# A change to a kernel

A Trainium2 kernel in raw Bass. Each change is traced through the code before it is run; then its result is given, and at the end why.

## The inputs

From the reference program:

~~~python
kernel_name = 'mk_adj_ffn_d1_adj_r2_6c1e4a'
~~~

The reference program's inputs, by name, type and shape:

~~~text
x: float32 [2048, 512]
adj: float32 [2048, 2048]
L0_gnn_W_seq: float32 [512, 512]
L0_gnn_a1: float32 [32]
L0_gnn_a2: float32 [32]
L0_gnn_W_out: float32 [512, 512]
L0_gnn_b_out: float32 [512]
L0_ffn_g1: float32 [512]
L0_ffn_w_qkv: float32 [512, 1536]
L0_ffn_w_o: float32 [512, 512]
L0_ffn_g2: float32 [512]
L0_ffn_w_router: float32 [512, 8]
L0_ffn_w1: float32 [8, 512, 1024]
L0_ffn_w2: float32 [8, 1024, 512]
~~~

## The kernel

This version passes the check below. Parts that the changes do not touch are left out, as marked.

~~~python
from contextlib import ExitStack
import concourse.bass as bass
import numpy as np
from concourse import mybir
F32 = mybir.dt.float32
F32R = mybir.dt.float32r
BF16 = mybir.dt.bfloat16
I32 = mybir.dt.int32
U32 = mybir.dt.uint32
ALU = mybir.AluOpType
ACT = mybir.ActivationFunctionType
AX = mybir.AxisListType.X
ds = bass.ds
P = 128
N, D = 2048, 512
T = N // P
KD = D // P
H, DH = 16, 32
LN_EPS, RMS_EPS = 1e-5, 1e-6
ALPHA = 0.2
BANK = 512
# ... lines 22 to 29 left out
    def sb(self, name, shape, dt=F32):
        return self.ctx.enter_context(self.nc.sbuf_tensor(f"{self.name}_{name}", shape, dt))
# ... lines 32 to 35 left out
        self.eng, self.sem, self.n = eng, sem, 0
# ... lines 37 to 43 left out
def stage_sequence(nc, sem, keep, x, adj, w_seq, a1, a2):
    seq, adjT, s1, s2 = keep["seq"], keep["adjT"], keep["s1"], keep["s2"]
    with Stage(nc, "a") as st:
        X = keep["V"]
        xT = st.sb("xT", [P, KD, N])
# ... lines 49 to 58 left out
        ps_t = [st.ps(f"t{i}", [P, BANK]) for i in range(2)]
        ps_s = [st.ps(f"s{i}", [P, BANK]) for i in range(2)]
# ... lines 61 to 71 left out
        ident, ident_b = keep["ident"], keep["ident_b"]
        consts = keep["consts_ready"]
        with nc.Block() as block:
# ... lines 75 to 153 left out
            def _(pe):
# ... lines 155 to 164 left out
                def turn(t):
                    r = t % 2
                    pe.wait_ge(adj_ready[r], t // 2 + 1)
                    if t >= 2:
                        pe.wait_ge(stored[r], t // 2)
                    for j in range(T):
                        mm = pe.transpose(ps_a[r][:, j * P:(j + 1) * P], adj_b[r][:, j * P:(j + 1) * P], ident_b[:, :])
                    mm.then_inc(turned[r], 1)
# ... lines 173 to 192 left out
def stage_factors(nc, sem, keep, uac_dram):
    s1, s2, ident = keep["s1"], keep["s2"], keep["ident"]
    fB, fD, bias, Dp = (keep[n] for n in ("B", "D", "bias", "Dp"))
    with Stage(nc, "f") as st:
# ... lines 197 to 204 left out
        rows = st.sb("rows", [P, 6, P])
# ... lines 206 to 271 left out
def stage_masks(nc, sem, keep, uac_dram, near_dram):
# ... lines 273 to 275 left out
    with Stage(nc, "m") as st:
# ... lines 277 to 280 left out
        R = work[:, :].rearrange("p (t c) -> p t c", t=T)
        U, V = st.sb("U", [P, BANK]), work[:, 0:BANK]
# ... lines 283 to 295 left out
        setup, link = sem("m_setup"), sem("m_link")
# ... lines 297 to 308 left out
        with nc.Block() as block:
# ... lines 310 to 326 left out
            def _(sp):
                def row(n, h):
# ... lines 329 to 381 left out
            def _(dve):
# ... lines 383 to 432 left out
                def near_scale(c):
# ... lines 434 to 436 left out
                    cut = slice(c * BANK, (c + 1) * BANK)
# ... lines 438 to 469 left out
            def _(pe):
# ... lines 471 to 489 left out
                for h in range(H):
# ... lines 491 to 497 left out
                    for j in range(T):
                        n = h * T + j
                        first, last = j == 0, j == T - 1
# ... lines 501 to 521 left out
def stage_gnn_output(nc, sem, keep, x, w_out, b_out, g1, xe_dram):
    hT, X1, xgT, mv, rstd, ident = (keep[n] for n in ("hT", "X1", "xgT", "mv", "rstd", "ident"))
    with Stage(nc, "o") as st:
# ... lines 525 to 534 left out
        ps_t = [st.ps(f"t{i}", [P, BANK]) for i in range(2)]
        ps_s = [st.ps(f"s{i}", [P, BANK]) for i in range(2)]
# ... lines 537 to 539 left out
        ve_ready, sd_ready, y_ready, ms_ready, xg_ready, t_full, t_ready = (
# ... lines 541 to 633 left out
EXPERTS, FFN, TOP, CAP = 8, 1024, 2, 640
ROWS = 3 * DH
NC = N // BANK
def stage_qkv(nc, sem, keep, w_qkv, cos, sin, parts_dram):
    xgT, V = keep["xgT"], keep["V"]
    with Stage(nc, "q") as st:
# ... lines 640 to 643 left out
        turn = [st.sb(f"turn{i}", [P, BANK]) for i in range(2)]
# ... lines 645 to 651 left out
        sent = [sem(f"q_sent{i}") for i in range(2)]
        jobs = [(m, g, c) for m in range(2) for g in range(KD) for c in range(NC)]
        with nc.Block() as block:
            @block.sync
            def _(sp):
# ... lines 657 to 661 left out
                for n, (m, g, c) in enumerate(jobs):
                    sp.wait_ge(parts_ready, n + 1)
                    for z, part in enumerate((hi, lo)):
                        sp.dma_start(parts_dram[2 * m + z, g * P:(g + 1) * P, c * BANK:(c + 1) * BANK],
                                     part[n % 2][:, :].bitcast(F32)).then_inc(sent[n % 2], 16)
                for r in range(2):
                    sp.wait_ge(sent[r], 32 * len(jobs) // 2)
# ... lines 669 to 691 left out
            def _(act):
                for t in range(T):
                    act.wait_ge(full, t + 1)
                    act.activation(V[:, t, :], ps[t % 4][:, :], ACT.Copy).then_inc(v_done, 1)
                for n in range(len(jobs)):
# ... lines 697 to 700 left out
                    act.activation(raw[n % 2][:, :], ps[n % 4][:, :], ACT.Copy).then_inc(raw_ready, 1)
# ... lines 702 to 711 left out
            def _(dve):
                lk = Link(dve, link)
                dve.wait_ge(t_in, 32)
                for n, (m, g, c) in enumerate(jobs):
# ... lines 716 to 721 left out
                    if n >= 2:
                        dve.wait_ge(sent[r], 32 * (n // 2))
                    lk(dve.tensor_copy(hi[r][:, :], swap[r][:, :]))
                    dve.tensor_tensor(lo[r][:, :], swap[r][:, :], hi[r][:, :].bitcast(F32), ALU.subtract).then_inc(parts_ready, 1)
def stage_attention(nc, sem, keep, parts_dram, o_dram):
    V, ident, ident_b = keep["V"], keep["ident"], keep["ident_b"]
    SCALE = float(DH) ** -0.5
    BIG = -1e30
    QUADS, G = H // 4, 4
    STEPS = [(c, kt, max(0, kt - 4 * c) * P) for c in range(NC) for kt in range(4 * c + 4)]
    NS = len(STEPS)
    BEGIN = {c: min(s for s in range(NS) if STEPS[s][0] == c) for c in range(NC)}
    END = {c: max(s for s in range(NS) if STEPS[s][0] == c) for c in range(NC)}
# ... lines 735 to 741 stand in the diff
            mine.insert(LATE, ("turn", c - 1))
        ENTRIES += mine
    ENTRIES.append(("turn", NC - 1))
    NE = len(ENTRIES)
    LAST_OF = {c: max(i for i, (kind, p) in enumerate(ENTRIES) if kind == "piece" and p[1] // 4 == c) for c in range(NC)}
    FIRST_OF = {c: min(i for i, (kind, p) in enumerate(ENTRIES) if kind == "piece" and p[1] // 4 == c) for c in range(NC)}
    HALF = NS // 2
    def even(s, s0, s1, n0, n1):
        return n0 + (n1 - n0) * (s + 1 - s0) // (s1 - s0)
    AHEAD = 16 + 1 + 32 + 1 + 32
# ... lines 752 to 758 stand in the diff
        return even(min(s, HALF), 0, HALF + 1, AHEAD, NE)
    def next_until(q, s):
# ... lines 761 to 775 stand in the diff
        triq, trik = st.sb("triq", [P, P], BF16), st.sb("trik", [P, P], BF16)
        rm = st.sb("rm", [P, G, T, NC])
        m = st.sb("m", [P, G, 4])
        mT = st.sb("mT", [4 * G, P], F32R)
        out = [st.sb(f"out{i}", [P, BANK]) for i in range(2)]
        den = [st.sb(f"den{i}", [P, BANK]) for i in range(2)]
        ps_s = st.ps("s", [P, G, BANK])
        ps_o, ps_d = st.ps("o", [P, BANK]), st.ps("d", [P, BANK])
# ... lines 784 to 789 stand in the diff
        exp_done = [sem(f"t_exp{z}") for z in range(2)]
        summed = [sem(f"t_summed{z}") for z in range(2)]
        pv_done, den_done, o_copied, d_copied, entry_full, entry_read, m_ready, mT_ready, setup, link = (
            sem("t_" + n) for n in ("pv", "dend", "o_copied", "d_copied", "ef", "er", "m_ready", "mTr", "setup", "link"))
        o_sent = [sem(f"t_o_sent{i}") for i in range(2)]
        d_sent = [sem(f"t_d_sent{i}") for i in range(2)]
# ... lines 796 to 826 stand in the diff
                    cut = slice(c * BANK, (c + 1) * BANK)
                    sp.wait_ge(o_copied, u + 1)
                    for h in range(G):
                        row = (q * G + h) * OUT
                        sp.dma_start(o_dram[row:row + DH, cut], out[u % 2][h * DH:(h + 1) * DH, :]).then_inc(o_sent[u % 2], 16)
                    sp.wait_ge(d_copied, u + 1)
# ... lines 833 to 844 stand in the diff
                        load_q(q + 1, 0)
                    store(q, 0)
                    maxima(q, 2)
                    if more:
                        load_q(q + 1, 1)
                    store(q, 1)
                    maxima(q, 3)
                    if more:
                        load_q(q + 1, 2)
                    store(q, 2)
                    if more:
                        maxima(q + 1, 0)
                        maxima(q + 1, 1)
                        load_q(q + 1, 3)
                    if q + 2 < QUADS:
                        load_k(q + 2)
                    store(q, 3)
                for i in range(2):
                    sp.wait_ge(o_sent[i], 64 * QUADS * NC // 2)
                    sp.wait_ge(d_sent[i], 64 * QUADS * NC // 2)
            @block.gpsimd
            def _(pool):
# ... lines 867 to 877 stand in the diff
                    if k >= 1:
                        pool.wait_ge(den_done, k)
                    for z in range(2):
                        pool.wait_ge(exp_done[z], a + 2)
                        two = slice(2 * z, 2 * z + 2)
                        if wide < off:
                            pool.tensor_copy(total[:, two, wide:off], E[a % 3][:, two, wide:off]).then_inc(summed[z], 1)
                        pool.tensor_tensor(total[:, two, off:BANK], E[a % 3][:, two, off:BANK],
                                           E[(a + 1) % 3][:, two, off:BANK], ALU.add).then_inc(summed[z], 1)
            def denominators_out(act, u):
                q, c = divmod(u, NC)
                act.wait_ge(den_done, (q * NS + END[c] + 1) // 2)
                if u >= 2:
                    act.wait_ge(d_sent[u % 2], 64 * (u // 2))
                act.activation(den[u % 2][:, :], ps_d[:, :], ACT.Copy).then_inc(d_copied, 1)
            @block.scalar
            def _(act):
                for n in range(QUADS * NS):
                    q, s = divmod(n, NS)
                    c, kt, off = STEPS[s]
                    for z in range(2):
# ... lines 899 to 902 left out
                        two = slice(2 * z, 2 * z + 2)
                        act.activation(E[n % 3][:, two, off:BANK], ps_s[:, two, off:BANK], ACT.Exp,
                                       scale=SCALE).then_inc(exp_done[z], 1)
                    if n >= 3 and (n - 3) % NS in END.values():
                        u = (n - 3) // NS * NC + STEPS[(n - 3) % NS][0]
                        denominators_out(act, u)
                denominators_out(act, QUADS * NC - 1)
# ... lines 910 to 918 stand in the diff
                    dve.wait_ge(pv_done, q * NS + END[c] + 1)
                    if u >= 2:
                        dve.wait_ge(o_sent[u % 2], 64 * (u // 2))
                    dve.tensor_copy(out[u % 2][:, :], ps_o[:, :]).then_inc(o_copied, 1)
                def entry(q, i):
                    kind, what = ENTRIES[i]
                    dve.wait_ge(entry_full, q * NE + i + 1)
                    if kind == "turn":
                        c = what
                        u = q * NC + c
                        if u >= 1:
                            dve.wait_ge(m_in[(u - 1) % NC], 64 * ((u - 1) // NC + 1))
                        lk(dve.tensor_copy(mT[:, :], ps_m[i % 2][0:4 * G, 0:P]))
                        dve.sem_inc(mT_ready, 1)
                        dve.sem_inc(entry_read, 1)
                        return
                    h, t, ch, w = what
                    dve.tensor_reduce(rm[:, h, t, ch:ch + 1], ps_m[i % 2][:, 0:w], AX, ALU.max).then_inc(entry_read, 1)
                    c = t // 4
                    if i == LAST_OF[c]:
                        dve.wait_ge(entry_read, q * NE + i + 1)
                        lk(dve.tensor_reduce(m[:, :, :], rm[:, :, 4 * c:4 * c + 4, 0:c + 1], AX, ALU.max))
                        lk(dve.tensor_scalar(m[:, :, :], m[:, :, :], -1.0, None, ALU.mult))
                        dve.sem_inc(m_ready, 1)
                own, coming = START, 0
                for i in range(START):
                    entry(0, i)
                for q in range(QUADS):
                    for s in range(NS):
                        upto, later = own_until(q, s), next_until(q, s)
                        first = (upto - own + later - coming + 1) // 2
                        done = 0
                        for g in range(2):
                            while own < upto and (g == 1 or done < first):
                                entry(q, own)
                                own += 1
                                done += 1
                            while coming < later and (g == 1 or done < first):
                                entry(q + 1, coming)
                                coming += 1
                                done += 1
                            if g == 0 and s in END.values():
                                copy(q, STEPS[s][0])
                    own, coming = coming, 0
            @block.tensor
            def _(pe):
                def entry(q, i):
                    kind, what = ENTRIES[i]
                    n = q * NE + i
                    if kind == "turn":
                        pe.wait_ge(m_ready, q * NC + what + 1)
                        if n >= 2:
                            pe.wait_ge(entry_read, n - 1)
                        pe.transpose(ps_m[i % 2][0:4 * G, 0:P], m[:, :, :].rearrange("p h t -> p (h t)"),
                                     ident[:, :]).then_inc(entry_full, 1)
                        return
# ... lines 975 to 990 stand in the diff
                def scores(n, z):
                    q, s = divmod(n, NS)
# ... lines 993 to 1004 stand in the diff
                def values(n):
                    q, s = divmod(n, NS)
                    c, kt, off = STEPS[s]
                    if kt == 0 and n:
                        pe.wait_ge(o_copied, q * NC + c)
                    for z in range(2):
                        pe.wait_ge(exp_done[z], n + 1)
                    for h in range(G):
                        mm = pe.matmul(ps_o[h * DH:(h + 1) * DH, off:BANK], V[:, kt, (q * G + h) * DH:(q * G + h + 1) * DH],
                                       E[n % 3][:, h, off:BANK], start=(kt == 0), stop=(kt == 4 * c + 3))
                    mm.then_inc(pv_done, 1)
                def denominators(k):
                    q, s = divmod(2 * k, NS)
                    c, kt, off = STEPS[s]
                    last = kt == 4 * c + 2
                    if kt == 0 and k:
                        pe.wait_ge(d_copied, q * NC + c)
                    for z in range(2):
                        pe.wait_ge(summed[z], SUMS[k + 1])
                    for h in range(G):
# ... lines 1025 to 1031 stand in the diff
                for z in range(2):
                    scores(0, z)
                for q in range(QUADS):
# ... lines 1035 to 1050 stand in the diff
                                done += 1
                            while coming < later and done < goal:
# ... lines 1053 to 1058 stand in the diff
    X1, Z, mv, rstd, prob, ident = (keep[n] for n in ("X1", "Z", "mv", "rstd", "prob", "ident"))
    with Stage(nc, "r") as st:
        W, Wr = st.sb("w", [P, KD, D]), st.sb("wr", [P, KD, EXPERTS])
        oT = st.sb("oT", [P, KD, N])
        share = st.sb("share", [P, H * N // P])
        by = [st.sb(f"by{c}", [P, KD, BANK]) for c in range(2)]
# ... lines 1065 to 1072 left out
        ps_t = [st.ps(f"t{i}", [P, BANK]) for i in range(2)]
        ps_l = st.ps("l", [P, BANK])
        o_in = [sem(f"r_o_in{c}") for c in range(NC)]
        by_in = [sem(f"r_by_in{c}") for c in range(2)]
        den_in, share_ready, share_out, o_ready = (sem("r_" + n) for n in ("den_in", "share", "share_out", "o_ready"))
        w_in, link, full, y_ready, ms_ready, ve_ready, sd_ready, z_ready, zT_full, zT_ready = (
            sem("r_" + n) for n in ("w_in", "link", "full", "y", "ms", "ve", "sd", "z", "zTf", "zTr"))
        lg_full, res_ready, res_out, shifted, exp_done = (sem("r_" + n) for n in ("lg", "res", "res_out", "shift", "exp"))
        with nc.Block() as block:
            @block.sync
            def _(sp):
                ov = o_dram.rearrange("(h d) n -> h d n", d=DH + 1)
                sp.dma_start(share[:, :], ov[:, DH, :].rearrange("h (b q) -> h b q", b=P // H)).then_inc(den_in, 16)
                ok = ov.rearrange("(k g) d n -> g d k n", k=KD)
                for c in range(NC):
                    for g in range(P // DH):
                        sp.dma_start(oT[g * DH:(g + 1) * DH, :, c * BANK:(c + 1) * BANK],
                                     ok[g, 0:DH, :, c * BANK:(c + 1) * BANK]).then_inc(o_in[c], 16)
# ... lines 1091 to 1099 left out
            def _(pool):
# ... lines 1101 to 1104 left out
                for c in range(NC):
                    if c >= 2:
                        pool.wait_ge(o_ready, c - 1)
                    for g in range(P // DH):
                        pool.dma_start(by[c % 2][g * DH:(g + 1) * DH, :, :],
                                       rv[g, :, c * BANK:(c + 1) * BANK].partition_broadcast(DH)).then_inc(by_in[c % 2], 16)
                for t in range(T):
                    pool.wait_ge(y_ready, t + 1)
                    pool.tensor_tensor(X1[:, t, :], X1[:, t, :], Z[:, t, :], ALU.add).then_inc(res_ready, 1)
            @block.tensor
            def _(pe):
                pe.wait_ge(w_in, 48)
                for t in range(T):
                    if t % 4 == 0:
                        pe.wait_ge(o_ready, t // 4 + 1)
                    if t >= 4:
                        pe.wait_ge(y_ready, t - 3)
# ... lines 1122 to 1142 left out
            def _(act):
                for t in range(T):
                    act.wait_ge(y_ready, t + 1)
# ... lines 1146 to 1150 left out
                for t in range(T):
# ... lines 1152 to 1154 left out
                    act.activation(zT[t % 2][:, :, :], ps_t[t % 2][:, :].rearrange("p (k q) -> p k q", q=P),
                                   ACT.Copy).then_inc(zT_ready, 1)
# ... lines 1157 to 1159 left out
            def _(dve):
# ... lines 1161 to 1163 left out
                for t in range(T):
                    if t % 4 == 0:
# ... lines 1166 to 1168 left out
                        part = oT[:, :, c * BANK:(c + 1) * BANK]
# ... lines 1170 to 1194 left out
def stage_slots(nc, sem, keep, xe_dram):
    Z, prob, gate, place = (keep[n] for n in ("Z", "prob", "gate", "place"))
    E = EXPERTS
    with Stage(nc, "s") as st:
# ... lines 1199 to 1201 left out
        rank, G, sel, over, tie, tmp, slot = (st.sb(n, [P, T, E]) for n in ("rank", "G", "sel", "over", "tie", "tmp", "slot"))
# ... lines 1203 to 1206 left out
        first = st.sb("first", [P, E])
        onesb, before = st.sb("onesb", [P, P], BF16), st.sb("before", [P, P], BF16)
# ... lines 1209 to 1214 left out
        setup, link, hit_ready, counted, kept_ready, placed, index_ready, scattered = (
# ... lines 1216 to 1218 left out
        with nc.Block() as block:
            @block.gpsimd
            def _(pool):
# ... lines 1222 to 1227 left out
                pool.affine_select(out=lower[:, :, :], in_=lower[:, :, :], compare_op=ALU.is_gt, fill=0.0,
                                   base=0, pattern=[[1, E], [-1, E]], channel_multiplier=0).then_inc(setup, 1)
                pool.affine_select(out=before[:, :], in_=before[:, :], compare_op=ALU.is_gt, fill=0.0,
                                   base=0, pattern=[[1, P]], channel_multiplier=-1).then_inc(setup, 1)
# ... lines 1232 to 1239 left out
            def _(dve):
                lk = Link(dve, link)
                dve.wait_ge(setup, 5 + E)
# ... lines 1243 to 1296 left out
            def _(pe):
                pe.wait_ge(setup, 5 + E)
# ... lines 1299 to 1310 left out
ST = CAP // P
HC = CAP // 2
def stage_experts(nc, sem, keep, w1, w2, xe_dram, ye_dram):
    ident = keep["ident"]
    with Stage(nc, "e") as st:
# ... lines 1316 to 1318 left out
        xe = st.sb("xe", [P, ST, D])
        xT = [st.sb(f"xT{n}", [P, KD, CAP], F32R) for n in ("h", "l")]
        hT = [st.sb(f"hT{n}", [P, FK, CAP], F32R) for n in ("h", "l")]
        ye = [st.sb(f"ye{i}", [P, D]) for i in range(2)]
        ps_h = [st.ps(f"h{i}", [P, BANK]) for i in range(4)]
        ps_t = [st.ps(f"t{i}", [P, BANK]) for i in range(2)]
        ps_y = [st.ps(f"y{i}", [P, BANK]) for i in range(2)]
        w1_in, w2_in, xe_in = sem("e_w1_in"), sem("e_w2_in"), sem("e_xe_in")
        w1_high, w1_ready, w2_high, w2_ready = (sem("e_" + n) for n in ("w1h", "w1r", "w2h", "w2r"))
        w1_used, w2_used = sem("e_w1_used"), sem("e_w2_used")
        x_full, x_high, x_ready = sem("e_xf"), sem("e_xh"), sem("e_xr")
        h_full, h_high, h_ready = sem("e_hf"), sem("e_hh"), sem("e_hr")
        y_full, y_ready = sem("e_yf"), sem("e_yr")
# ... lines 1332 to 1337 stand in the diff
            @block.sync
            def _(sp):
                def load(e, first=False):
                    if not first:
                        sp.wait_ge(w1_ready, e * 4)
                    sp.dma_start(w1r[:, :, :], w1[ds(e, 1), :, :].rearrange("e (k p) f -> p (e k) f", p=P)).then_inc(w1_in, 16)
                    if not first:
                        sp.wait_ge(x_full, e * ST)
                    sp.dma_start(xe[:, :, :], xe_dram[ds(e * CAP, CAP), :].rearrange("(s p) d -> p s d", p=P)).then_inc(xe_in, 16)
                    if not first:
# ... lines 1348 to 1358 stand in the diff
                        pool.wait_ge(y_sent[s % 2], e * (16 * (3 if s % 2 == 0 else 2)) + 16 * (s // 2 + 1))
            def split_plan(eng, which, e, n, high):
                raw, parts, cut, arrived, used, hs, rs = (
                    (w1r, w1s, w1c, w1_in, w1_used, w1_high, w1_ready) if which == 1 else
                    (w2r, w2s, w2c, w2_in, w2_used, w2_high, w2_ready))
                if high:
                    if n == 0:
                        eng.wait_ge(arrived, e * 16 + 16)
                        eng.wait_ge(used, e + 1)
                    eng.activation(cut(parts[0], n), cut(raw, n), ACT.Copy).then_inc(hs, 1)
                else:
                    eng.wait_ge(hs, e * 4 + n + 1)
                    eng.tensor_tensor(cut(parts[1], n), cut(raw, n), cut(parts[0], n).bitcast(F32),
# ... lines 1372 to 1384 stand in the diff
                            split_plan(act, 2, e, n // 4, True)
# ... lines 1386 to 1407 stand in the diff
                            split_plan(dve, 2, e, n // 4, False)
                        dve.wait_ge(h_high, e * HN + n + 1)
                        f, half = n // 2, n % 2
# ... lines 1411 to 1449 stand in the diff
                            pe.wait_ge(x_ready, e * ST + ST)
# ... lines 1451 to 1457 stand in the diff
                            for wp, xp in PARTS:
                                mm = pe.matmul(ps_h[n % 4][:, 0:HC], w1s[wp][:, k, f * P:(f + 1) * P],
                                               xT[xp][:, k, half * HC:(half + 1) * HC],
                                               start=(m == 0), stop=(m == 3 * KD - 1))
                                m += 1
# ... lines 1463 to 1475 stand in the diff
                            for wp, hp in PARTS:
                                mm = pe.matmul(ps_y[s % 2][:, :], hT[hp][:, f, s * P:(s + 1) * P], w2s[wp][:, f, :],
# ... lines 1478 to 1495 stand in the diff
    with Stage(nc, "c") as st:
        base = st.sb("base", [P, T, D])
        part = [[st.sb(f"part{i}{c}", [P, D]) for c in range(TOP)] for i in range(R)]
        base_in = [sem(f"c_base_in{i}") for i in range(4)]
        got = [sem(f"c_got{i}") for i in range(R)]
        link, used, done, sent = (sem("c_" + n) for n in ("link", "used", "done", "sent"))
        rv = res_dram.rearrange("(t p) d -> p t d", p=P)
        ov = out.rearrange("(t p) d -> p t d", p=P)
        with nc.Block() as block:
            @block.sync
            def _(sp):
                for c in range(4):
                    sp.dma_start(base[:, 4 * c:4 * c + 4, :], rv[:, 4 * c:4 * c + 4, :]).then_inc(base_in[c], 16)
                for t in range(0, T, 2):
                    sp.wait_ge(done, t + 2)
                    sp.dma_start(ov[:, t:t + 2, :], base[:, t:t + 2, :]).then_inc(sent, 16)
                sp.wait_ge(sent, 16 * T // 2)
            @block.gpsimd
            def _(pool):
                for t in range(T):
                    if t >= R:
                        pool.wait_ge(used, t - R + 1)
                    for c in range(TOP):
                        pool.indirect_dma_start(out=part[t % R][c][:, :], out_offset=None, in_=ye_dram,
                                                in_offset=bass.IndirectOffsetOnAxis(ap=place[:, c, t:t + 1], axis=0),
                                                bounds_check=EXPERTS * CAP - 1, oob_is_err=False).then_inc(got[t % R], 16)
            @block.vector
            def _(dve):
                lk = Link(dve, link)
                for t in range(T):
# ... lines 1526 to 1532 left out
                    dve.sem_inc(done, 1)
# ... lines 1534 to 1540 left out
def program(nc, ins, outs, scratch, upto=99):
    sems = {}
    ctx = ExitStack()
    with ctx:
        def sem(name):
            if name not in sems:
                sems[name] = nc.alloc_semaphore(name=name)
            return sems[name]
        def recycle():
            nc.clear_and_free_semaphores(list(sems.values()))
# ... lines 1551 to 1553 left out
        with Stage(nc, "all") as whole:
            keep["ident"], keep["ident_b"] = whole.sb("ident", [P, P]), whole.sb("ident_b", [P, P], BF16)
            keep["prob"] = whole.sb("prob", [P, T, EXPERTS])
            keep["gate"], keep["place"] = whole.sb("gate", [P, TOP, T]), whole.sb("place", [P, TOP, T], U32)
            with Stage(nc, "k") as k:
                rows = k.sb("rows", [P, T * D])
# ... lines 1560 to 1585 left out
                stage_slots(nc, sem, keep, scratch["xe"])
            stage_experts(nc, sem, keep, ins["L0_ffn_w1"], ins["L0_ffn_w2"], scratch["xe"], scratch["ye"])
            stage_combine(nc, sem, keep, scratch["res"], scratch["ye"], outs[0])
# ... lines 1589 to 1605 left out
~~~

## The check

Each version is built for the chip and then run in the instruction-level simulator with its race detector on. The run must end, and the outputs must be finite and agree with the reference within bounds. A version can fail by a data race, a semaphore race, a deadlock, NaN or inf, wrong values, a read of memory that it has not written, or a refusal by the build. The simulator fills memory that was never written with NaN and refuses most reads of bytes that still belong to an earlier tile.

## Change 1, to the kernel above

~~~diff
--- before.py
+++ after.py
@@ -735,7 +735,7 @@
     def pieces(c):
         return [(h, t, ch, BANK if ch < t // 4 else (t % 4 + 1) * P)
                 for h in range(G) for t in range(4 * c, 4 * c + 4) for ch in range(c + 1)]
-    ENTRIES, LATE = [], 4
+    ENTRIES, LATE = [], 3
     for c in range(NC):
         mine = [("piece", p) for p in pieces(c)]
         if c:
@@ -752,7 +752,7 @@
     def own_until(q, s):
         if q == 0:
             if s < 2:
-                return even(s, 0, 2, 33, 49)
+                return even(s, 0, 2, START, 49)
             if s < 9:
                 return even(s, 2, 9, 49, 98)
             return even(min(s, HALF), 9, HALF + 1, 98, NE)
@@ -761,15 +761,15 @@
         if q == QUADS - 1 or s <= HALF:
             return 0
         return even(s, HALF + 1, NS, 0, AHEAD)
-    START = 33
+    START = 28
     SUMS = [0]
     for k in range(QUADS * NS // 2):
         SUMS.append(SUMS[k] + (2 if STEPS[2 * k % NS][2] < STEPS[(2 * k + 1) % NS][2] else 1))
     K1 = ROWS + 1
     OUT = DH + 1
     with Stage(nc, "t") as st:
-        Q = [st.sb(f"Q{h}", [P, N], F32R) for h in range(G)]
-        K = [[st.sb(f"K{r}{h}", [P, N], F32R) for h in range(G)] for r in range(2)]
+        Q = st.sb("Q", [P, G, N], F32R)
+        K = [st.sb(f"K{r}", [P, G, N], F32R) for r in range(2)]
         E = [st.sb(f"E{i}", [P, G, BANK]) for i in range(3)]
         total = st.sb("total", [P, G, BANK])
         ones = st.sb("ones", [P, DH])
@@ -784,6 +784,7 @@
         ps_m = [st.ps(f"m{i}", [P, BANK]) for i in range(2)]
         k_first = [sem(f"t_k_first{c}") for c in range(NC)]
         k_in = [sem(f"t_k_in{r}") for r in range(2)]
+        k_ones = [sem(f"t_k_ones{r}") for r in range(2)]
         q_in = [sem(f"t_q_in{c}") for c in range(NC)]
         m_in = [sem(f"t_m_in{c}") for c in range(NC)]
         s_full = [sem(f"t_s_full{z}") for z in range(2)]
@@ -796,31 +797,27 @@
         with nc.Block() as block:
             @block.sync
             def _(sp):
-                def rows(q, h, order):
-                    row = (q * G + h) * DH
-                    return [(b, parts_dram[part, row:row + DH, :]) for b, part in enumerate(order)]
+                def rows(q, part, cut=slice(0, N)):
+                    return parts_dram[part, q * G * DH:(q + 1) * G * DH, cut].rearrange("(g d) n -> d g n", g=G)
                 def load_k(q):
                     if q >= 2:
                         sp.wait_ge(s_full[1], (q - 1) * NS)
-                    for h in range(G):
-                        for b, src in rows(q, h, (2, 3, 2)):
-                            sp.dma_start(K[q % 2][h][b * DH:(b + 1) * DH, :].bitcast(F32), src).then_inc(k_in[q % 2], 16)
+                    for b, part in enumerate((2, 3, 2)):
+                        sp.dma_start(K[q % 2][b * DH:(b + 1) * DH, :, :].bitcast(F32), rows(q, part)).then_inc(k_in[q % 2], 16)
                 def load_k_first(c):
                     cut = slice(c * BANK, (c + 1) * BANK)
-                    for h in range(G):
-                        for b, src in rows(0, h, (2, 3, 2)):
-                            sp.dma_start(K[0][h][b * DH:(b + 1) * DH, cut].bitcast(F32), src[:, cut]).then_inc(k_first[c], 16)
+                    for b, part in enumerate((2, 3, 2)):
+                        sp.dma_start(K[0][b * DH:(b + 1) * DH, :, cut].bitcast(F32), rows(0, part, cut)).then_inc(k_first[c], 16)
                 def load_q(q, c):
                     if q >= 1:
                         sp.wait_ge(s_full[1], (q - 1) * NS + END[c] + 1)
                     cut = slice(c * BANK, (c + 1) * BANK)
-                    for h in range(G):
-                        for b, src in rows(q, h, (0, 0, 1)):
-                            sp.dma_start(Q[h][b * DH:(b + 1) * DH, cut].bitcast(F32), src[:, cut]).then_inc(q_in[c], 16)
+                    for b, part in enumerate((0, 0, 1)):
+                        sp.dma_start(Q[b * DH:(b + 1) * DH, :, cut].bitcast(F32), rows(q, part, cut)).then_inc(q_in[c], 16)
                 def maxima(q, c):
                     sp.wait_ge(mT_ready, q * NC + c + 1)
                     for h in range(G):
-                        sp.dma_start(Q[h][ROWS:K1, c * BANK:(c + 1) * BANK].bitcast(F32).rearrange("p (t q) -> p t q", t=4),
+                        sp.dma_start(Q[ROWS:K1, h, c * BANK:(c + 1) * BANK].bitcast(F32).rearrange("p (t q) -> p t q", t=4),
                                      mT[4 * h:4 * h + 4, :].bitcast(F32)).then_inc(m_in[c], 16)
                 def store(q, c):
                     u = q * NC + c
@@ -833,12 +830,15 @@
                     for h in range(G):
                         row = (q * G + h) * OUT + DH
                         sp.dma_start(o_dram[row:row + 1, cut], den[u % 2][h * DH:h * DH + 1, :]).then_inc(d_sent[u % 2], 16)
-                for c in range(NC):
+                for c in range(2):
                     load_q(0, c)
                     load_k_first(c)
                 maxima(0, 0)
+                for c in range(2, NC):
+                    load_q(0, c)
+                    load_k_first(c)
+                maxima(0, 1)
                 load_k(1)
-                maxima(0, 1)
                 for q in range(QUADS):
                     more = q + 1 < QUADS
                     if more:
@@ -867,11 +867,15 @@
                 pool.memset(triq[:, :], 0.0).then_inc(setup, 1)
                 pool.memset(trik[:, :], 0.0).then_inc(setup, 1)
                 pool.memset(ones[:, :], 1.0).then_inc(setup, 1)
-                pool.wait_ge(setup, 3 + 2 * G)
+                pool.wait_ge(setup, 3)
                 pool.affine_select(out=triq[:, :], in_=triq[:, :], compare_op=ALU.is_ge, fill=BIG,
                                    base=0, pattern=[[-1, P]], channel_multiplier=1).then_inc(setup, 1)
                 pool.affine_select(out=trik[:, :], in_=trik[:, :], compare_op=ALU.is_ge, fill=BIG,
                                    base=0, pattern=[[1, P]], channel_multiplier=-1).then_inc(setup, 1)
+                pool.wait_ge(setup, 5)
+                for r in range(2):
+                    pool.memset(K[r][ROWS:K1, :, :].bitcast(F32), 1.0).then_inc(k_ones[r], 1)
+                    pool.wait_ge(k_ones[r], 1)
                 for k in range(QUADS * NS // 2):
                     a = 2 * k
                     wide, off = STEPS[a % NS][2], STEPS[(a + 1) % NS][2]
@@ -910,9 +914,6 @@
             @block.vector
             def _(dve):
                 lk = Link(dve, link)
-                for r in range(2):
-                    for h in range(G):
-                        dve.memset(K[r][h][ROWS:K1, :].bitcast(F32), 1.0).then_inc(setup, 1)
                 lk(dve.memset(rm[:, :, :, :], -3e38))
                 def copy(q, c):
                     u = q * NC + c
@@ -975,16 +976,16 @@
                     h, t, ch, w = what
                     c = t // 4
                     if i == FIRST_OF[c]:
-                        pe.wait_ge(q_in[c], 192 * (q + 1))
+                        pe.wait_ge(q_in[c], 48 * (q + 1))
                         if q == 0:
-                            pe.wait_ge(k_first[c], 192)
+                            pe.wait_ge(k_first[c], 48)
                         elif c == 0:
-                            pe.wait_ge(k_in[q % 2], 192 * ((q + 1) // 2))
+                            pe.wait_ge(k_in[q % 2], 48 * ((q + 1) // 2))
                     if n >= 2:
                         pe.wait_ge(entry_read, n - 1)
                     diag = ch == c
-                    mm = pe.matmul(ps_m[i % 2][:, 0:w], Q[h][0:ROWS, t * P:(t + 1) * P],
-                                   K[q % 2][h][0:ROWS, ch * BANK:ch * BANK + w], start=True, stop=not diag)
+                    mm = pe.matmul(ps_m[i % 2][:, 0:w], Q[0:ROWS, h, t * P:(t + 1) * P],
+                                   K[q % 2][0:ROWS, h, ch * BANK:ch * BANK + w], start=True, stop=not diag)
                     if diag:
                         mm = pe.matmul(ps_m[i % 2][:, w - P:w], ident_b[:, :], triq[:, :], start=False, stop=True)
                     mm.then_inc(entry_full, 1)
@@ -993,12 +994,14 @@
                     c, kt, off = STEPS[s]
                     if s == BEGIN[c] and z == 0:
                         pe.wait_ge(m_in[c], 64 * (q + 1))
+                        if c == 0 and q < 2:
+                            pe.wait_ge(k_ones[q], 1)
                     if n >= 1:
                         pe.wait_ge(exp_done[z], n)
                     diag = kt >= 4 * c
                     for h in (2 * z, 2 * z + 1):
-                        mm = pe.matmul(ps_s[:, h, off:BANK], K[q % 2][h][0:K1, kt * P:(kt + 1) * P],
-                                       Q[h][0:K1, c * BANK + off:(c + 1) * BANK], start=True, stop=not diag)
+                        mm = pe.matmul(ps_s[:, h, off:BANK], K[q % 2][0:K1, h, kt * P:(kt + 1) * P],
+                                       Q[0:K1, h, c * BANK + off:(c + 1) * BANK], start=True, stop=not diag)
                         if diag:
                             mm = pe.matmul(ps_s[:, h, off:off + P], ident_b[:, :], trik[:, :], start=False, stop=True)
                     mm.then_inc(s_full[z], 1)
@@ -1025,7 +1028,7 @@
                         mm = pe.matmul(ps_d[h * DH:(h + 1) * DH, off:BANK], ones[:, :], total[:, h, off:BANK],
                                        start=(kt == 0), stop=last)
                     mm.then_inc(den_done, 1)
-                pe.wait_ge(setup, 5 + 2 * G)
+                pe.wait_ge(setup, 5)
                 own, coming = START, 0
                 for i in range(START):
                     entry(0, i)
@@ -1035,16 +1038,10 @@
                     for s in range(NS):
                         n = q * NS + s
                         upto, later = own_until(q, s), next_until(q, s)
-                        first = (upto - own + later - coming + 1) // 2
                         done = 0
-                        for g in range(4):
-                            if g < 2 and n + 1 < QUADS * NS:
-                                scores(n + 1, g)
-                            if g == 2:
-                                if n >= 2 and n % 2 == 0:
-                                    denominators(n // 2 - 1)
-                                values(n)
-                            goal = (first // 2, first, first, upto - own + later - coming + done)[g]
+                        whole = upto - own + later - coming
+                        for g in range(3):
+                            goal = ((whole + 3) // 4, (whole + 1) // 2, whole)[g]
                             while own < upto and done < goal:
                                 entry(q, own)
                                 own += 1
@@ -1053,6 +1050,11 @@
                                 entry(q + 1, coming)
                                 coming += 1
                                 done += 1
+                            if g < 2 and n + 1 < QUADS * NS:
+                                scores(n + 1, g)
+                        if n >= 2 and n % 2 == 0:
+                            denominators(n // 2 - 1)
+                        values(n)
                     own, coming = coming, 0
                 denominators(QUADS * NS // 2 - 1)
 def stage_router(nc, sem, keep, w_o, g2, w_router, o_dram, rec_dram, res_dram):
@@ -1332,6 +1334,7 @@
         y_sent = [sem(f"e_ys{i}") for i in range(2)]
         PARTS = ((0, 0), (0, 1), (1, 0))
         HN = 2 * FK
+        BEHIND = {0: (0, 1), 1: (2,), 2: (3,), 3: (4,), 4: ()}
         w1c = lambda a, n: a[:, n, :]
         w2c = lambda a, n: a[:, 2 * n:2 * n + 2, :]
         with nc.Block() as block:
@@ -1348,11 +1351,11 @@
                         sp.wait_ge(w2_ready, e * 4)
                     sp.dma_start(w2r[:, :, :], w2[ds(e, 1), :, :].rearrange("e (f p) d -> p (e f) d", p=P)).then_inc(w2_in, 16)
                 load(0, first=True)
-                with sp.Fori(1, EXPERTS) as e:
+                for e in range(1, EXPERTS):
                     load(e)
             @block.gpsimd
             def _(pool):
-                with pool.Fori(0, EXPERTS) as e:
+                for e in range(EXPERTS):
                     for s in range(ST):
                         pool.wait_ge(y_ready, e * ST + s + 1)
                         pool.dma_start(ye_dram[ds(e * CAP + s * P, P), :], ye[s % 2][:, :]).then_inc(y_sent[s % 2], 16)
@@ -1372,13 +1375,15 @@
                                       ALU.subtract).then_inc(rs, 1)
             @block.scalar
             def _(act):
+                def tokens(e, s):
+                    act.wait_ge(x_full, e * ST + s + 1)
+                    act.activation(xT[0][:, :, s * P:(s + 1) * P],
+                                   ps_t[s % 2][:, :].rearrange("p (k q) -> p k q", q=P), ACT.Copy).then_inc(x_high, 1)
                 def inputs(e):
-                    for n in range(4):
-                        split_plan(act, 1, e, n, True)
                     for s in range(ST):
-                        act.wait_ge(x_full, e * ST + s + 1)
-                        act.activation(xT[0][:, :, s * P:(s + 1) * P],
-                                       ps_t[s % 2][:, :].rearrange("p (k q) -> p k q", q=P), ACT.Copy).then_inc(x_high, 1)
+                        if s < 4:
+                            split_plan(act, 1, e, s, True)
+                        tokens(e, s)
                 def hidden(e):
                     for n in range(HN):
                         if n % 4 == 0:
@@ -1386,22 +1391,17 @@
                         act.wait_ge(h_full, e * HN + n + 1)
                         f, half = n // 2, n % 2
                         act.activation(hT[0][:, f, half * HC:(half + 1) * HC], ps_h[n % 4][:, 0:HC], ACT.Relu).then_inc(h_high, 1)
-                inputs(0)
-                with act.Fori(0, EXPERTS - 1) as e:
+                for e in range(EXPERTS):
+                    inputs(e)
                     hidden(e)
-                    inputs(e + 1)
-                hidden(EXPERTS - 1)
             @block.vector
             def _(dve):
-                def inputs(e):
-                    for n in range(4):
-                        split_plan(dve, 1, e, n, False)
-                    for s in range(ST):
-                        dve.wait_ge(x_high, e * ST + s + 1)
-                        cut = xT[0][:, :, s * P:(s + 1) * P]
-                        dve.tensor_tensor(xT[1][:, :, s * P:(s + 1) * P],
-                                          ps_t[s % 2][:, :].rearrange("p (k q) -> p k q", q=P), cut.bitcast(F32),
-                                          ALU.subtract).then_inc(x_ready, 1)
+                def tokens(e, s):
+                    dve.wait_ge(x_high, e * ST + s + 1)
+                    cut = xT[0][:, :, s * P:(s + 1) * P]
+                    dve.tensor_tensor(xT[1][:, :, s * P:(s + 1) * P],
+                                      ps_t[s % 2][:, :].rearrange("p (k q) -> p k q", q=P), cut.bitcast(F32),
+                                      ALU.subtract).then_inc(x_ready, 1)
                 def hidden(e):
                     for n in range(HN):
                         if n % 4 == 0:
@@ -1411,39 +1411,38 @@
                         cut = slice(half * HC, (half + 1) * HC)
                         dve.scalar_tensor_tensor(hT[1][:, f, cut], ps_h[n % 4][:, 0:HC], 0.0,
                                                  hT[0][:, f, cut].bitcast(F32), ALU.max, ALU.subtract).then_inc(h_ready, 1)
-                def outputs(e, first=False):
+                def output(e, s):
+                    dve.wait_ge(y_full, e * ST + s + 1)
+                    sent = e * (16 * (3 if s % 2 == 0 else 2)) + 16 * (s // 2)
+                    if sent:
+                        dve.wait_ge(y_sent[s % 2], sent)
+                    dve.tensor_copy(ye[s % 2][:, :], ps_y[s % 2][:, :]).then_inc(y_ready, 1)
+                for s in range(ST):
+                    if s < 4:
+                        split_plan(dve, 1, 0, s, False)
+                    tokens(0, s)
+                for e in range(EXPERTS):
+                    hidden(e)
                     for s in range(ST):
-                        dve.wait_ge(y_full, e * ST + s + 1)
-                        if s >= 2:
-                            dve.wait_ge(y_sent[s % 2], e * (16 * (3 if s % 2 == 0 else 2)) + 16 * (s // 2))
-                        elif not first:
-                            dve.wait_ge(y_sent[s % 2], e * (16 * (3 if s % 2 == 0 else 2)))
-                        dve.tensor_copy(ye[s % 2][:, :], ps_y[s % 2][:, :]).then_inc(y_ready, 1)
-                inputs(0)
-                hidden(0)
-                inputs(1)
-                outputs(0, first=True)
-                with dve.Fori(1, EXPERTS - 1) as e:
-                    hidden(e)
-                    inputs(e + 1)
-                    outputs(e)
-                hidden(EXPERTS - 1)
-                outputs(EXPERTS - 1)
+                        if e + 1 < EXPERTS and s < 4:
+                            split_plan(dve, 1, e + 1, s, False)
+                        output(e, s)
+                        if e + 1 < EXPERTS:
+                            for n in BEHIND[s]:
+                                tokens(e + 1, n)
             @block.tensor
             def _(pe):
                 pe.sem_inc(w1_used, 1)
                 pe.sem_inc(w2_used, 1)
-                def turn(e, first=False):
-                    pe.wait_ge(xe_in, e * 16 + 16)
-                    for s in range(ST):
-                        if s >= 2:
-                            pe.wait_ge(x_ready, e * ST + s - 1)
-                        elif not first:
-                            pe.wait_ge(x_ready, e * ST)
-                        for k in range(KD):
-                            mm = pe.transpose(ps_t[s % 2][:, k * P:(k + 1) * P], xe[:, s, k * P:(k + 1) * P], ident[:, :])
-                        mm.then_inc(x_full, 1)
-                def hidden(e, first=False):
+                def turn(e, s):
+                    if s == 0:
+                        pe.wait_ge(xe_in, e * 16 + 16)
+                    if e * ST + s >= 2:
+                        pe.wait_ge(x_ready, e * ST + s - 1 if s >= 2 else e * ST)
+                    for k in range(KD):
+                        mm = pe.transpose(ps_t[s % 2][:, k * P:(k + 1) * P], xe[:, s, k * P:(k + 1) * P], ident[:, :])
+                    mm.then_inc(x_full, 1)
+                def hidden(e):
                     for n in range(HN):
                         f, half = n // 2, n % 2
                         if n == 0:
@@ -1451,7 +1450,7 @@
                             pe.wait_ge(w1_ready, e * 4 + 4)
                         if n >= 4:
                             pe.wait_ge(h_ready, e * HN + n - 3)
-                        elif not first:
+                        elif e:
                             pe.wait_ge(h_ready, e * HN)
                         m = 0
                         for k in range(KD):
@@ -1463,13 +1462,13 @@
                         mm.then_inc(h_full, 1)
                     pe.wait_ge(h_full, e * HN + HN)
                     pe.sem_inc(w1_used, 1)
-                def outputs(e, first=False):
+                def outputs(e):
                     pe.wait_ge(h_ready, e * HN + HN)
                     pe.wait_ge(w2_ready, e * 4 + 4)
                     for s in range(ST):
                         if s >= 2:
                             pe.wait_ge(y_ready, e * ST + s - 1)
-                        elif not first:
+                        elif e:
                             pe.wait_ge(y_ready, e * ST)
                         m = 0
                         for f in range(FK):
@@ -1478,18 +1477,16 @@
                                                start=(m == 0), stop=(m == 3 * FK - 1))
                                 m += 1
                         mm.then_inc(y_full, 1)
+                        if e + 1 < EXPERTS:
+                            for n in BEHIND[s]:
+                                turn(e + 1, n)
                     pe.wait_ge(y_full, e * ST + ST)
                     pe.sem_inc(w2_used, 1)
-                turn(0, first=True)
-                hidden(0, first=True)
-                turn(1)
-                outputs(0, first=True)
-                with pe.Fori(1, EXPERTS - 1) as e:
+                for s in range(ST):
+                    turn(0, s)
+                for e in range(EXPERTS):
                     hidden(e)
-                    turn(e + 1)
                     outputs(e)
-                hidden(EXPERTS - 1)
-                outputs(EXPERTS - 1)
 def stage_combine(nc, sem, keep, res_dram, ye_dram, out):
     gate, place = keep["gate"], keep["place"]
     R = 4
~~~

### Trace

1. The hunks in order.
   - ENTRIES: `LATE` 4 to 3, `START` 33 to 28.
   - Q and K: four [P, N] tiles each become one [P, G, N] tile.
   - New semaphores `k_ones[r]`. The loads become 3 DMAs per block with rearranged DRAM rows, and the waits drop from 192 to 48. SP start order changes.
   - Pool takes over the memset of K row 96, DVE loses it, and the `setup` waits become 3 and 5.
   - PE `scores` waits on `k_ones`. The PE step loop is reordered: entries, scores, then `denominators`, then `values`.
   - Experts: Fori loops become Python loops, and token splits and turns interleave through `BEHIND`.

2. Entry indices. The c=0 group has 16 pieces (0..15). The c=1 group has 32 pieces plus turn 0 at index 16+3 = 19, covering 16..48. The c=2 group starts at 49 with turn 1 at 52 and ends at 97. The c=3 group starts at 98 with turn 2 at 101, and turn 3 is 163. NE = 164. Is turn 0 inside the prologue? `START` = 28 is above 19, so `maxima(0, 0)` can be met. It needs only the c=0 and c=1 loads, and both are issued before it.

3. Are the turns early enough for `scores`? `own_until(0, s)` gives 38, 49 for s = 0, 1. For s = 2, 3 it gives 49+49*1//7 = 56 and 63. It reaches 98 at s=8, 103 at s=9 and 164 at s=20. Turn 1 (52) is done in s=2, and `scores(4)` comes in s=3. Turn 2 (101) is done in s=9, before `scores(12)` in s=11. Turn 3 is done by s=20, before `scores(24)` in s=23. For later q, 82+82*6//21 = 105 at s=5 passes 101. The turn indices close.

4. Q and K loads. `rows` picks 128 DRAM rows and views them as d g n, which is [32, 4, cut]. The destination `Q[b * DH:(b + 1) * DH, :, cut]` is also [32, 4, 512], and its partition comes from dim 0. Three DMAs of 16 give 48 per c, so `48 * (q + 1)` is the full count. For `k_in[q % 2]`, q=1 gives 48, q=2 gives 48*(3//2) = 48 on r=0, and q=3 gives 96. They agree. Head h occupies rows q*128+h*32, the same as the old `(q * G + h) * DH`. The byte total is the same as before.

5. Row 96. Pool writes `K[r][ROWS:K1, :, :]` with 1.0 and increments `k_ones[r]`. PE waits `k_ones[q]` for q = 0 and 1 at c=0, before the first `scores` of each. The maxima pieces read only `0:ROWS`, so they do not touch that row. Partition 96 is disjoint from the load rows 0..95. `setup` now gets 3 memsets and 2 selects, and PE waits 5. This closes.

6. PE step order against DVE. The old PE loop put `values(n)` at g == 2, with goals (first//2, first, first, all), so only `first` entries came before it. The new loop uses `goal = ((whole + 3) // 4, (whole + 1) // 2, whole)[g]` and calls `values(n)` after all three trips. All entries of step s therefore precede `values(n)`. The DVE loop is not changed: it computes `first`, does that many in g=0, and then runs `if g == 0 and s in END.values(): copy(q, STEPS[s][0])`. `copy` begins with `dve.wait_ge(pv_done, q * NS + END[c] + 1)`. Can PE finish the rest of the entries while DVE is parked in that wait? PE holds two `ps_m` buffers, guarded by `pe.wait_ge(entry_read, n - 1)`.

7. First trips by hand at q=0.
   - s=0: entries 28..37 on both engines, then `values(0)`. 0 is not an END, so DVE does not wait for it.
   - s=1: 38..48. s=2: 49..55, with turn 1 at 52. DVE's turn 1 waits `m_in[0]` at 64, which `maxima(0, 0)` supplies. No block.
   - s=3 = END[0], since c=0 has kt 0..3. `own` = 56, `upto` = 63, `later` = `coming` = 0, so `whole` = 7 and DVE's `first` = (7+1)//2 = 4.
   - DVE reads 56, 57, 58 and 59. `entry_read` has then received 60 increments (entries 0..59, one each). DVE next enters `copy(0, 0)` and waits `pv_done` >= 4.
   - PE, g=0: goal (7+3)//4 = 2, entries 56 and 57, then `scores(4, 0)`. g=1: goal 4, entries 58 and 59, then `scores(4, 1)`. g=2: goal 7, entries 60, 61 and 62.
   - Entry 60 waits `entry_read` >= 59 and passes. Entry 61 waits 60 and passes. Entry 62 waits 61, and the value stays at 60.

8. Can anything else supply that 61st increment? `entry_read` is raised only in DVE's `entry`, once per piece or turn. Entry 60 is DVE's g=1 work, placed after `copy`. `pv_done` is raised only in `values`, and `values(3)` stands after entry 62 in PE's stream, so `pv_done` is 3. `scores(4, *)` needs `m_in[1]`, issued by `maxima(0, 1)` after turn 1, so PE does reach entry 62. PE waits for DVE and DVE waits for PE. The counts are fixed, so timing does not matter.

9. Would the old loop have escaped this? It issued `values(3)` after 4 entries, and DVE then copied and read on. The constants of the passing code agree with that order. At later END steps the remainder can be small: for s=11, even(11) = 98+66*3//12 = 114 against 109 at s=10 (98+66*2//12), so `whole` = 5, `first` = 3 and 2 remain, which passes. Step 3 is the one that closes the cycle.

10. Remaining places, briefly. In the experts, `BEHIND` covers turns 0..4 in order on both PE and DVE. PE's turn(e+1, 0) waits `x_ready` e*5+5, already met before `hidden(e)`. Turn(e+1, 2) after output 1 waits `x_ready` for token 0, which DVE performs after output 0. Turn 3 needs token 1, also after output 0. The y_sent counts keep 3 and 2 stores of 16 per expert. Nothing fails earlier, and this stage comes after attention.

11. Weighing. The loads, the counts, row 96 and the turn placement close. The wait cycle at q=0, s=3 is certain on every schedule and lies in attention, ahead of the expert changes. No earlier race or refusal was found. The forecast is a hang, with PE at entry 62 on `entry_read` >= 61 and DVE in `copy(0, 0)` on `pv_done` >= 4.

Verdict before the run: it deadlocks (chance of passing: 3 in 100).

### Result

The version deadlocked.

~~~text
DeadlockException: Deadlock detected!
simulate(): machine quiescent with 19 timeline(s) still parked — deadlock:
  core 0 I-15575: parked on SemWait { wait: SyncWait { sync_type: semaphore, id: 156, ant_name: Some("t_o_copied"), wait_mode: sem_ge_imm, wait_value: Some(1), wait_reg: None }, receive_overhead_ns: 0 }
  core 0 I-15891: parked on SemWait { wait: SyncWait { sync_type: semaphore, id: 155, ant_name: Some("t_dend"), wait_mode: sem_ge_imm, wait_value: Some(2), wait_reg: None }, receive_overhead_ns: 8 }
  core 0 I-16372: parked on SemWait { wait: SyncWait { sync_type: semaphore, id: 148, ant_name: Some("t_s_full0"), wait_mode: sem_ge_imm, wait_value: Some(6), wait_reg: None }, receive_overhead_ns: 4 }
  core 0 I-17800: parked on SemWait { wait: SyncWait { sync_type: semaphore, id: 154, ant_name: Some("t_pv"), wait_mode: sem_ge_imm, wait_value: Some(4), wait_reg: None }, receive_overhead_ns: 7 }
[cut]
~~~

## Trying a fix

Steps 6 to 8 found it: `t_pv` at 4 is DVE in `copy(0, 0)`; `t_o_copied` at 1 fits SP's `store(0, 0)` downstream; PE's own line is cut. The copy must follow all entries of its step, as `values(n)` now does; mending DVE keeps PE's new order.

~~~diff
--- before.py
+++ after.py
@@ -959,5 +959,5 @@
                                 coming += 1
                                 done += 1
-                            if g == 0 and s in END.values():
+                            if g == 1 and s in END.values():
                                 copy(q, STEPS[s][0])
                     own, coming = coming, 0
~~~

At step 3 DVE now reads entries 56 to 62, so PE passes entry 62 and issues `values(3)` before `copy(0, 0)` needs it. `values(4)` still waits for `o_copied` at 1. At the END steps 3, 11, 23 and 39 no turn waits on a store that the later copy holds back. The main risk is a race or count in the reworked loads or experts that the hang hid; their printed counts close. Chance of passing: 87 in 100.

The patched version passed the check.

The pass confirms that the cycle is gone, and the check found no second fault behind it in attention or the experts; the patched version was not run on a chip. The patch cures the fault: DVE reads all entries of a step before `copy`. That is more than the rule needs: up to two entries of the step may stay behind the copy, since `ps_m` has two buffers, so the fifth read at step 3 would already let PE pass entry 62. It gives up entries behind that copy within the step, and the `first` split no longer affects DVE's order. Issuing `values(n)` earlier in PE's loop is another place, at the cost of the new order.

## Why change 1 failed

The deciding rule comes from the code: each stream waits in order, and two `ps_m` buffers bound how far PE's entries may lead DVE's reads. Before the change, `values(n)` came at `g == 2`, ahead of the remaining entries, and that protected the same DVE code. A chip would be harmed too: the Trainium skill's page "Debugging Trainium Hangs" names unsatisfiable semaphore waits as a cause of hangs.

The trace in hindsight. Steps 6 to 8 decided it, and their figures hold on a recount. Step 9's figures for s=11 also hold: 109 to 114 leaves two entries after `first` = 3, and the last, entry 113, needs `entry_read` at 112, which DVE has supplied. The failing run never completed attention, so it could not test step 10. The patched version keeps the expert loops as changed and ran through them, which bears out that step's reading that they end.

To carry over. When one engine's loop moves a producer behind more work on a bounded double buffer, walk the partner engine's unchanged loop beside it at each step where it blocks on that producer, and compare the entries left over with the number of buffers.
